# A change to a kernel

A Trainium2 kernel in Tile for eight cores. Each change is traced through the code before it is run; then its result is given, and at the end why.

## The inputs

From the reference program:

~~~python
kernel_name = 'mk_conv_preact_d2_conv_nchw256_0dce19'
~~~

The reference program's inputs, by name, type and shape, before any split over the cores:

~~~text
x: bfloat16 [16, 256, 64, 64]
L0_conv_W_qkv: bfloat16 [384, 256]
L0_conv_W_out: bfloat16 [256, 128]
L0_conv_b_out: bfloat16 [256]
L0_conv_g_norm: bfloat16 [256]
L0_conv_g_out: bfloat16 [256]
L1_conv_w_qkv: bfloat16 [768, 256]
L1_conv_w_dw: bfloat16 [768, 1, 5, 5]
L1_conv_w_pw: bfloat16 [96, 8, 8]
L1_conv_w_proj: bfloat16 [256, 512]
L1_conv_bn_gamma: bfloat16 [256]
L1_conv_bn_beta: bfloat16 [256]
L1_conv_bn_mean: bfloat16 [256]
L1_conv_bn_var: bfloat16 [256]
~~~

## The kernel

This version passes the check below. Parts that the changes do not touch are left out, as marked.

~~~python
import contextlib
import ml_dtypes
import numpy as np
import concourse.bass as bass
import concourse.tile as tile
from concourse import mybir
from concourse.libnrt import ArmIdentity
from concourse.kernels.custom_comms.operand import get_peer_info
DT = mybir.dt
BF = DT.bfloat16
F32 = DT.float32
AF = mybir.ActivationFunctionType
ALU = mybir.AluOpType
AX = mybir.AxisListType
POOL = mybir.EngineType.Pool
CORES = ("core_a", "core_b", "hbm")
GROUPS = [list(range(8))]
NIMG = 2
OUT_CHUNKS = 4
OUT_PX = 4096 // OUT_CHUNKS
STAGE = 546
FIRST_STORES = 8
def input_shard_spec():
    return {
        "x": (CORES, None, None, None),
        "L1_conv_w_dw": (CORES, None, None, None),
        "L1_conv_w_pw": (CORES, None, None),
    }
def _tap_selection():
    s = np.zeros((100, 2, 88, 32), np.float32)
    for half in range(2):
        for q in range(88):
            if q < 24:
                r, yo, xo = q // 8, (q % 8) // 4, q % 4
            else:
                r, yo, xo = (q - 24) // 16, (q - 24) % 16 // 4, q % 4
            for ys in range(2):
                for xs in range(4):
                    ky, kx = 2 * r + ys - yo, 4 * half + xs - xo
                    if 0 <= ky < 5 and 0 <= kx < 5:
                        for c in range(4):
                            s[c * 25 + ky * 5 + kx, half, q, c * 8 + ys * 4 + xs] = 1.0
    return s
def _block_mask(n):
    i = np.arange(128) // n
    return (i[:, None] == i[None, :]).astype(np.float32)
class Kernel:
    def __init__(self, tc, ins, outs):
        self.tc, self.nc, self.ins, self.out = tc, tc.nc, ins, outs[0]
        self.flip = 0
    def act(self, out, in_, func=AF.Copy, **kw):
        return self.nc.scalar.activation(out, in_, func, **kw)
    def evict_biased(self, out, in_, bias):
        self.flip ^= 1
        if self.flip:
            self.act(out, in_, AF.Identity, bias=bias)
        else:
            self.nc.vector.tensor_scalar(out, in_, bias, None, ALU.add)
    def transpose(self, out, in_):
        k = in_.shape[0]
        self.nc.tensor.transpose(out, in_, self.ident[0:k, 0:k])
    def column(self, pool, name, n):
        nc = self.nc
        t = pool.tile([128, n], BF, name=f"{name}_b")
        nc.scalar.dma_start(out=t[:], in_=self.ins[name][:].rearrange("(b p) -> p b", p=128))
        f = self.const.tile([128, n], F32, name=f"{name}_f")
        nc.vector.tensor_copy(f[:], t[:])
        return f
    def table(self, name, array, dtype=BF, pool=None, queue=None):
        nc = self.nc
        array = array.astype(ml_dtypes.bfloat16 if dtype == BF else np.float32)
        t = (pool or self.const).tile(list(array.shape), dtype, name=name)
        (queue or nc.scalar).dma_start(out=t[:], in_=nc.inline_tensor(array, name=name + "_src")[:, :])
        return t
    def constants(self):
        nc, const = self.nc, self.const
        self.ident = self.table("ident", np.eye(128))
        self.mean8 = self.table("mean8", _block_mask(8) / 8.0, F32)
        self.ones = const.tile([128, 128], BF, name="ones")
        nc.vector.memset(self.ones[:], 1.0)
        self.eps = const.tile([128, 3], F32, name="eps")
        for i, e in enumerate((1e-5, 1e-12, 1e-15)):
            nc.vector.memset(self.eps[:, i : i + 1], e)
    def late_constants(self):
        self.mask32 = self.table("mask32", _block_mask(32) * 32.0**-0.5, F32)
        self.mask8 = self.table("mask8", _block_mask(8), F32)
        xs = np.arange(128) % 4
        self.edge = self.table("edge", np.where(np.arange(128) < 64, xs >= 2, xs < 2)[:, None], F32)
    def rsqrt(self, out, in_, eps_col, tmp):
        self.act(tmp, in_, AF.Ln, bias=self.eps[:, eps_col : eps_col + 1])
        self.act(out, tmp, AF.Exp, scale=-0.5)
    def conv_weights(self, setup):
        nc, tc, ins = self.nc, self.tc, self.ins
        dw = setup.tile([12, 200], BF, name="dw")
        nc.scalar.dma_start(out=dw[:], in_=ins["L1_conv_w_dw"][:, :, :, :].rearrange("(g c) u a b -> g (c u a b)", g=12))
        pw = setup.tile([96, 8], BF, name="pw")
        nc.scalar.dma_start(out=pw[:], in_=ins["L1_conv_w_pw"][:, :, :].rearrange("g o c -> (g o) c"))
        rep = self.table("rep", np.tile(np.repeat(np.eye(8), 8, 1), (1, 2)), pool=setup)
        sel = self.table("sel", _tap_selection().reshape(100, 5632), pool=setup)
        sel = sel[:].rearrange("k (a b c) -> k a b c", a=2, b=88)
        dwT = setup.tile([100, 2, 12], BF, name="dwT")
        for hf in range(2):
            pt = self.ps_a.tile([128, 1024], BF, name="psa")
            self.transpose(pt[0:100, 0:12], dw[:, 100 * hf : 100 * hf + 100])
            nc.vector.tensor_copy(dwT[:, hf, :], pt[0:100, 0:12])
        pwT = setup.tile([8, 96], BF, name="pwT")
        pt = self.ps_a.tile([128, 1024], BF, name="psa")
        self.transpose(pt[0:8, 0:96], pw[:])
        nc.vector.tensor_copy(pwT[:], pt[0:8, 0:96])
        pr = self.ps_b.tile([128, 512], F32, name="psb")
        nc.tensor.matmul(pr[:, 0:96], rep[:], pwT[:], start=True, stop=True)
        pwr = setup.tile([128, 12, 8], BF, name="pwr")
        nc.vector.tensor_copy(pwr[:], pr[:, 0:96].rearrange("p (g o) -> p g o", g=12))
        ps = self.ps_a.tile([128, 512], F32, name="psa")
        taps = dwT[:].rearrange("k f (h t) -> k f t h", t=3)
        for q in range(88):
            for half in range(2):
                for hf in range(2):
                    rows = ps[64 * half + 32 * hf : 64 * half + 32 * hf + 32]
                    if q < 24:
                        o, i = rows[:, 8 * q : 8 * q + 8], taps[:, hf, 1:3, :]
                    else:
                        o, i = rows[:, 96 + 4 * q : 100 + 4 * q], taps[:, hf, 0, :]
                    nc.tensor.matmul(o, sel[:, half, q, :], i, start=True, stop=True, tile_position=(0, 64 * half + 32 * hf))
        bkv = setup.tile([128, 2, 4, 24], BF, name="bkv")
        nc.vector.tensor_copy(bkv[:], ps[:, 0:192].rearrange("p (q t h) -> p t h q", t=2, h=4))
        bq = setup.tile([128, 4, 64], BF, name="bq")
        nc.vector.tensor_copy(bq[:], ps[:, 192:448].rearrange("p (q h) -> p h q", h=4))
        wl = setup.tile([128, 3584], BF, name="wl")
        pwv = pwr[:].rearrange("p (h t) o -> p t h o", t=3)
        for t in range(3):
            for h in range(4):
                if t:
                    at = 768 * (t - 1) + 192 * h
                    o = wl[:, at : at + 192].rearrange("p (q o) -> p q o", o=8)
                    i0 = bkv[:, t - 1, h, :].unsqueeze(2).to_broadcast([128, 24, 8])
                    i1 = pwv[:, t, h, :].unsqueeze(1).to_broadcast([128, 24, 8])
                else:
                    o = wl[:, 1536 + 512 * h : 2048 + 512 * h].rearrange("p (r o x) -> p r o x", r=4, o=8)
                    i0 = bq[:, h, :].rearrange("p (r x) -> p r x", r=4).unsqueeze(2).to_broadcast([128, 4, 8, 16])
                    i1 = pwv[:, t, h, :].unsqueeze(1).unsqueeze(3).to_broadcast([128, 4, 8, 16])
                nc.vector.tensor_tensor(o, i0, i1, ALU.mult)
        self.wd = self.dram.tile([128, 8, 3584], BF, name="wd")
        gather = contextlib.ExitStack()
        cc = gather.enter_context(tc.collective(replica_groups=GROUPS, shared_outs=[self.wd[:]], sems=1))
        inc = cc.remote_dma_broadcast_einops(
            self.wd[:], wl[:], remote_sem=cc.sems[0], repeat="R p f -> S p R f"
        )
        def finish():
            cc.wait_inc(cc.sems[0], inc, acquire=[self.wd[:]])
            gather.close()
        return finish
    def weights0(self, setup):
        nc, ins, const, V = self.nc, self.ins, self.const, self.nc.vector
        self.w0 = const.tile([128, 2, 384], BF, name="w0")
        nat = setup.tile([128, 3, 256], BF, name="nat0")
        nc.sync.dma_start(out=nat[:], in_=ins["L0_conv_W_qkv"][:, :].rearrange("(b p) c -> p b c", p=128))
        g_norm = self.column(setup, "L0_conv_g_norm", 2)
        gn16 = const.tile([128, 2], F32, name="gn16")
        V.tensor_scalar(gn16[:], g_norm[:], 16.0, None, ALU.mult)
        for cb in range(2):
            pt = self.ps_a.tile([128, 1024], BF, name="psa")
            for b in range(3):
                self.transpose(pt[:, 128 * b : 128 * b + 128], nat[:, b, 128 * cb : 128 * cb + 128])
            V.tensor_scalar(self.w0[:, cb, :], pt[:, 0:384], gn16[:, cb : cb + 1], None, ALU.mult)
        g_out = self.column(setup, "L0_conv_g_out", 2)
        b_out = self.column(setup, "L0_conv_b_out", 2)
        self.g16 = const.tile([128, 2], F32, name="g16")
        V.tensor_scalar(self.g16[:], g_out[:], 16.0, None, ALU.mult)
        self.b_out = b_out
        self.bg = const.tile([128, 2], F32, name="bg")
        V.tensor_tensor(self.bg[:], b_out[:], self.g16[:], ALU.mult)
        self.wo = const.tile([128, 256], BF, name="wo")
        nat = setup.tile([128, 2, 128], BF, name="nat1")
        nc.sync.dma_start(out=nat[:], in_=ins["L0_conv_W_out"][:, :].rearrange("(b p) c -> p b c", p=128))
        pt = self.ps_a.tile([128, 1024], BF, name="psa")
        for b in range(2):
            self.transpose(pt[:, 128 * b : 128 * b + 128], nat[:, b, :])
        V.tensor_copy(self.wo[:], pt[:, 0:256])
    def weights1(self, setup):
        nc, ins, const, V = self.nc, self.ins, self.const, self.nc.vector
        gamma = self.column(setup, "L1_conv_bn_gamma", 2)
        beta = self.column(setup, "L1_conv_bn_beta", 2)
        mean = self.column(setup, "L1_conv_bn_mean", 2)
        var = self.column(setup, "L1_conv_bn_var", 2)
        tmp = const.tile([128, 2], F32, name="bntmp")
        inv = const.tile([128, 2], F32, name="bninv")
        self.rsqrt(inv[:], var[:], 0, tmp[:])
        V.tensor_tensor(inv[:], inv[:], gamma[:], ALU.mult)
        self.bnb = const.tile([128, 2], F32, name="bnb")
        V.tensor_tensor(tmp[:], mean[:], inv[:], ALU.mult)
        V.tensor_tensor(self.bnb[:], beta[:], tmp[:], ALU.subtract)
        self.w1 = const.tile([128, 2, 3, 2, 128], BF, name="w1")
        nat = setup.tile([128, 6, 256], BF, name="nat2")
        nc.sync.dma_start(out=nat[:], in_=ins["L1_conv_w_qkv"][:, :].rearrange("(b p) c -> p b c", p=128))
        for cb in range(2):
            pt = self.ps_a.tile([128, 1024], BF, name="psa")
# ... lines 198 to 202 left out
        self.wp = const.tile([128, 4, 256], BF, name="wp")
        nat = setup.tile([128, 2, 512], BF, name="nat3")
# ... lines 205 to 207 left out
        pt = self.ps_a.tile([128, 1024], BF, name="psa")
        for blk in range(4):
# ... lines 210 to 213 left out
    def group_norm(self, src, ring, spare=None):
        nc, V = self.nc, self.nc.vector
        st = self.small.tile([128, 2, 8, 6], F32, name="bnst" + ring)
        mv = self.small.tile([128, 2, 2], F32, name="bnmv" + ring)
        sq = self.small.tile([128, 2], F32, name="gnsq" + ring)
        n = 2 if spare is None else 1
        for cb in range(n):
            for c in range(8):
                V.bn_stats(st[:, cb, c, :], src[:, cb, 512 * c : 512 * c + 512])
            V.bn_aggr(mv[:, cb, :], st[:, cb, :, :])
        V.tensor_tensor(sq[:, 0:n], mv[:, 0:n, 0], mv[:, 0:n, 0], ALU.mult)
        V.tensor_tensor(mv[:, 0:n, 1], mv[:, 0:n, 1], sq[:, 0:n], ALU.add)
        if spare is not None:
            sums = self.small.tile([128, 2, 2], F32, name="gnsums")
            for half in range(2):
                xh = src[:, 1, 2048 * half : 2048 * half + 2048]
                self.act(spare[:, 0:2048], xh, AF.Copy, accum_out=sums[:, half, 0:1])
                self.act(spare[:, 2048:4096], xh, AF.Square, accum_out=sums[:, half, 1:2])
            V.tensor_tensor(mv[:, 1, :], sums[:, 0, :], sums[:, 1, :], ALU.add)
            V.tensor_scalar(mv[:, 1, :], mv[:, 1, :], 1.0 / 4096, None, ALU.mult)
        ps = (self.ps_b if ring == "psb" else self.ps_a).tile([128, 512], F32, name=ring)
        nc.tensor.matmul(ps[:, 0:4], self.mean8[:], mv[:].rearrange("p a b -> p (a b)"), start=True, stop=True)
        g = self.small.tile([128, 2, 2], F32, name="gng" + ring)
        V.tensor_copy(g[:].rearrange("p a b -> p (a b)"), ps[:, 0:4])
        V.tensor_tensor(sq[:], g[:, :, 0], g[:, :, 0], ALU.mult)
        V.tensor_tensor(sq[:], g[:, :, 1], sq[:], ALU.subtract)
        V.tensor_scalar(sq[:], sq[:], 0.0, None, ALU.max)
        rstd = self.small.tile([128, 2], F32, name="gnrstd" + ring)
        nb = self.small.tile([128, 2], F32, name="gnnb" + ring)
        tmp = self.small.tile([128, 2], F32, name="gntmp" + ring)
        self.rsqrt(rstd[:], sq[:], 0, tmp[:])
        V.tensor_tensor(nb[:], g[:, :, 0], rstd[:], ALU.mult)
        V.tensor_scalar(nb[:], nb[:], -1.0, None, ALU.mult)
        return rstd, nb
    def load(self, img, X):
        nc = self.nc
        xin = self.ins["x"][img].rearrange("(cb p) h w -> p cb (h w)", p=128)
        for cb in range(2):
            for k in range(2):
                nc.sync.dma_start(out=X[:, cb, 2048 * k : 2048 * k + 2048], in_=xin[:, cb, 2048 * k : 2048 * k + 2048])
    def sum_squares(self, ps, t0, sq):
        for k in range(4):
            for cb in range(2):
                self.nc.tensor.matmul(
                    ps[:, t0 + k : t0 + k + 1],
                    sq[:, cb, 128 * k : 128 * k + 128],
                    self.ones[:, 0:1],
                    start=cb == 0,
                    stop=cb == 1,
                )
    def layer0(self, img, X):
        nc, V, T = self.nc, self.nc.vector, self.nc.tensor
        xin = self.ins["x"][img].rearrange("(cb p) h w -> p cb (h w)", p=128)
        qT = self.l0.tile([128, 4096], BF, name="qT")
# ... lines 268 to 272 left out
        ssq = self.ps_q.tile([128, 512], F32, name="psq")
        lnq = self.small.tile([128, 32], F32, name="lnq")
        iv = self.small.tile([128, 32], F32, name="ivq", bufs=2)
        for c in range(8):
            xc = X[:, :, 512 * c : 512 * c + 512]
            sq = self.l0.tile([128, 2, 512], BF, name="sq", bufs=2)
# ... lines 279 to 284 left out
        KV = self.l0.tile([128, 32, 258], BF, name="KV")
        V.memset(KV[:, :, 256:258], 1.0)
        for t4 in range(8):
            psq = self.ps_q.tile([128, 512], F32, name="psq")
            for pr in range(2):
                ps = self.ps_b.tile([128, 512], F32, name="psb")
# ... lines 291 to 299 left out
            mx = self.small.tile([128, 16], F32, name="qmx", bufs=2)
            V.tensor_reduce(mx[:], qv, AX.X, ALU.max)
            qs = self.l0.tile([128, 512], F32, name="qs")[:].rearrange("p (a b) -> p a b", b=32)
            V.tensor_tensor(qs, qv, mx[:].unsqueeze(2).to_broadcast([128, 16, 32]), ALU.subtract)
            eq = self.l0.tile([128, 512], BF, name="eq", bufs=2)[:].rearrange("p (a b) -> p a b", b=32)
# ... lines 305 to 312 left out
            sm = self.small.tile([128, 16], F32, name="qsum", bufs=2)
            V.tensor_reduce(sm[:], eq, AX.X, ALU.add)
            rs = self.small.tile([128, 16], F32, name="qrec", bufs=2)
            V.reciprocal(rs[:], sm[:])
            nc.gpsimd.tensor_tensor(eq, eq, rs[:].unsqueeze(2).to_broadcast([128, 16, 32]), ALU.mult)
            pt = self.ps_b.tile([128, 1024], BF, name="psb")
# ... lines 319 to 321 left out
        K = KV[:, :, 0:128]
        mt = self.l0.tile([128, 8, 128], BF, name="sq", bufs=2)
# ... lines 324 to 330 left out
        pt = self.ps_b.tile([128, 1024], BF, name="psb")
        self.transpose(pt[:, 0:128], mt[:, 0, :])
        km = self.small.tile([128, 1], F32, name="km")
        V.tensor_reduce(km[:], pt[:, 0:128], AX.X, ALU.max)
        dg = self.small.tile([128, 128], BF, name="kdiag")
        V.tensor_scalar(dg[:], self.ident[:], km[:, 0:1], None, ALU.mult)
        ps = self.ps_b.tile([128, 512], F32, name="psb")
        T.matmul(ps[:, 0:128], self.ones[:], dg[:], start=True, stop=True)
        mb = self.small.tile([128, 128], BF, name="kmb")
# ... lines 340 to 342 left out
        ctx = self.ps_q.tile([128, 512], F32, name="psq")
        for t in range(32):
            T.matmul(ctx[:, 0:129], KV[:, t, 0:128], KV[:, t, 128:257], start=t == 0, stop=t == 31)
        rd = self.small.tile([128, 1], F32, name="krec")
        V.reciprocal(rd[:], ctx[:, 128:129])
        cn = self.small.tile([128, 128], BF, name="ctxn")
        V.scalar_tensor_tensor(cn[:], ctx[:, 0:128], rd[:, 0:1], self.mask32[:], ALU.mult, ALU.mult)
        pt = self.ps_b.tile([128, 1024], BF, name="psb")
        self.transpose(pt[:, 0:128], cn[:])
        ct = self.small.tile([128, 128], BF, name="ctxT")
        V.tensor_copy(ct[:], pt[:, 0:128])
        ps = self.ps_b.tile([128, 512], F32, name="psb")
        T.matmul(ps[:, 0:256], ct[:], self.wo[:], start=True, stop=True)
        Mt = self.small.tile([128, 256], BF, name="Mt")
        V.tensor_copy(Mt[:], ps[:, 0:256])
        for c in range(8):
            sl = slice(512 * c, 512 * c + 512)
            xr = self.l0.tile([128, 2, 512], BF, name="xr", bufs=2)
            nc.sync.dma_start(out=xr[:], in_=xin[:, :, sl])
            og = self.l0.tile([128, 2, 512], BF, name="og", bufs=2)
            s2 = self.l0.tile([128, 2, 512], BF, name="sq", bufs=2)
            for ob in range(2):
                ps = self.ps_b.tile([128, 512], F32, name="psb")
                T.matmul(ps[:], Mt[:, 128 * ob : 128 * ob + 128], qT[:, sl], start=True, stop=True)
                self.act(s2[:, ob, :], ps[:], AF.Square, bias=self.b_out[:, ob : ob + 1])
                V.tensor_scalar(og[:, ob, :], ps[:], self.g16[:, ob : ob + 1], self.bg[:, ob : ob + 1], ALU.mult, ALU.add)
            ssq = self.ps_q.tile([128, 512], F32, name="psq")
            self.sum_squares(ssq, 0, s2)
            ln = self.small.tile([128, 4], F32, name="lno", bufs=2)
            iv = self.small.tile([128, 4], BF, name="ivo", bufs=2)
            self.rsqrt(iv[:], ssq[:, 0:4], 1, ln[:])
            ps = self.ps_b.tile([128, 512], F32, name="psb")
            for k in range(4):
                T.matmul(
                    ps[:, 128 * k : 128 * k + 128],
                    iv[:, k : k + 1].to_broadcast([128, 128]),
                    self.ident[:],
                    start=True,
                    stop=True,
                )
            ivb = self.l0.tile([128, 512], BF, name="eq", bufs=2)
            self.act(ivb[:], ps[:])
            for ob in range(2):
                V.tensor_tensor(og[:, ob, :], og[:, ob, :], ivb[:], ALU.mult)
                (V, nc.gpsimd)[ob].tensor_tensor(X[:, ob, sl], og[:, ob, :], xr[:, ob, :], ALU.add)
    def kv_weights(self, blk, Tk, Tv):
        nc, V, T = self.nc, self.nc.vector, self.nc.tensor
        acc = self.ps_c.tile([128, 512], F32, name="acc")
        for i in range(32):
            T.matmul(acc[:, 0:129], Tk[:, i, :], Tv[:, i, 0:129], start=i == 0, stop=i == 31)
        kv = self.small.tile([128, 128], BF, name="kvB")
        V.tensor_tensor(kv[:], acc[:, 0:128], self.mask8[:], ALU.mult)
        ks = self.small.tile([128, 1], F32, name="ksum")
        V.tensor_copy(ks[:], acc[:, 128:129])
        D = self.small.tile([128, 128], BF, name=f"D{blk}")
        V.tensor_scalar(D[:], self.mask8[:], ks[:, 0:1], None, ALU.mult)
        pt = self.ps_a.tile([128, 1024], BF, name="psa")
        self.transpose(pt[:, 0:128], kv[:])
        kt = self.small.tile([128, 128], BF, name="kvT")
        V.tensor_copy(kt[:], pt[:, 0:128])
        ps = self.ps_a.tile([128, 512], F32, name="psa")
        T.matmul(ps[:, 0:256], kt[:], self.wp[:, blk, :], start=True, stop=True)
        Fw = self.small.tile([128, 256], BF, name=f"F{blk}")
        V.tensor_copy(Fw[:], ps[:, 0:256])
        self.D[blk], self.F[blk] = D, Fw
    def normalise_q(self, blk):
        nc, V, T = self.nc, self.nc.vector, self.nc.tensor
        q = self.Q[blk]
        for c in range(8):
            sl = slice(512 * c, 512 * c + 512)
            ps = self.ps_a.tile([128, 512], F32, name="psa")
            T.matmul(ps[:], self.D[blk][:], q[:, sl], start=True, stop=True)
            self.act(ps[:], ps[:], AF.Ln, bias=self.eps[:, 2:3])
            r = self.l1.tile([128, 512], BF, name="r1", bufs=2)
            self.act(r[:], ps[:], AF.Exp, scale=-1.0)
            V.tensor_tensor(q[:, sl], q[:, sl], r[:], ALU.mult)
    def project(self, X, t, u):
        nc, T = self.nc, self.nc.tensor
        st = self.st[self.st_turn]
        self.st_turn ^= 1
        xv = X[:].rearrange("p cb (i y j x) -> p cb y x i j", i=32, y=2, j=16, x=4)
        for y in range(2):
            for x in range(4):
                ps = self.ps_a.tile([128, 512], F32, name="psa")
                for cb in range(2):
                    T.matmul(ps[:], self.w1n[:, cb, t, u, :], xv[:, cb, y, x], start=cb == 0, stop=cb == 1)
                ph, base = self.phase(y, x)
                self.evict_biased(st[:, ph, base : base + 512], ps[:], self.qkvb[:, 2 * t + u : 2 * t + u + 1])
        return st
    def phase(self, y, x):
        return 4 * y + (x + 2) % 4, 17 if x >= 2 else 16
    def pixel_major(self, st, dst, relu):
        for y in range(2):
            for xp in range(2):
                pt = self.ps_a.tile([128, 1024], BF, name="psa")
                for k in range(8):
                    ph, base = self.phase(y, 2 * xp + k // 4)
                    lo = base + 128 * (k % 4)
                    self.transpose(pt[:, 128 * k : 128 * k + 128], st[:, ph, lo : lo + 128])
                n = 8 * (2 * y + xp)
                src = pt[:].rearrange("p (a b) -> p a b", a=8)
                if relu:
                    self.nc.vector.tensor_scalar(dst[:, n : n + 8, 0:128], src, 0.0, None, ALU.max)
                else:
                    self.nc.vector.tensor_copy(dst[:, n : n + 8, 0:128], src)
    def windows(self, st, part):
        nc = self.nc
        G = self.l1.tile([128, 8, 544], BF, name="G", bufs=3)
        for k in range(8):
            src = st[64 * part + 8 * k : 64 * part + 8 * k + 8]
            self.last_dma = nc.sync.dma_start(out=G[0:64, k, :], in_=src[:, :, 0:544])
            nc.gpsimd.dma_start(out=G[64:128, k, :], in_=src[:, :, 1:545])
        for half in range(2):
            p = slice(64 * half, 64 * half + 64)
            edge = G[p].rearrange("p k (i j) -> p k i j", j=16)[:, :, :, 15 * half]
            nc.gpsimd.tensor_scalar(edge, edge, self.edge[p, 0:1], None, ALU.mult)
        return G
    def conv(self, st, t, u, dst):
        nc, T = self.nc, self.nc.tensor
        for part in range(2):
            G = self.windows(st, part)
            self.drip()
            if t == 0:
                self.conv_q(G, u, part, dst)
                continue
            W = self.l1.tile([128, 2048], BF, name="W", bufs=2)
            r0 = 4 * u + 2 * part
            nc.sync.dma_start(
                out=W[:, 0:1536].rearrange("p (r f) -> p r f", r=2), in_=self.wd[:, r0 : r0 + 2, 768 * (t - 1) : 768 * t]
            )
            for m in range(4):
                ps = self.ps_a.tile([128, 512], F32, name="psa")
                for k in range(8):
                    for r in range(3):
                        lo = 16 * (8 * m + r)
                        T.matmul(
                            ps[:, 64 * k : 64 * k + 64],
                            G[:, k, lo : lo + 128],
                            W[:, 192 * k + 64 * r : 192 * k + 64 * r + 64],
                            start=r == 0,
                            stop=r == 2,
                        )
                o = dst[:, 8 * m : 8 * m + 8, 64 * part : 64 * part + 64].rearrange("p x (g o) -> p g x o", o=8)
                self.act(o, ps[:].rearrange("p (g x o) -> p g x o", g=8, o=8), AF.Relu if t == 1 else AF.Copy)
    def conv_q(self, G, u, part, dst):
        nc, T = self.nc, self.nc.tensor
        for quad in range(2):
            W = self.l1.tile([128, 2048], BF, name="W", bufs=2)
            nc.sync.dma_start(out=W[:], in_=self.wd[:, 4 * u + 2 * part + quad, 1536:3584])
            self.drip()
            qs = self.l1.tile([128, 4, 256], BF, name="qagg", bufs=2)
            for pr in range(2):
                ps = self.ps_a.tile([128, 512], F32, name="psa")
                for k in range(2):
                    kk = 2 * pr + k
                    rows = G[:, 4 * quad + kk, :].rearrange("p (i j) -> p i j", j=16)
                    for r in range(4):
                        T.matmul(
                            ps[:, 256 * k : 256 * k + 256],
                            W[:, 512 * kk + 128 * r : 512 * kk + 128 * r + 128],
                            rows[:, r : r + 31 : 2, :],
                            start=r == 0,
                            stop=r == 3,
                        )
                self.act(qs[:, 2 * pr : 2 * pr + 2, :].rearrange("p a b -> p (a b)"), ps[:], AF.Relu)
            g = 8 * part + 4 * quad
            for k in range(4):
                o = dst[8 * (g + k) : 8 * (g + k) + 8, :].rearrange("o (x f) -> o x f", x=16)
                nc.gpsimd.dma_start(out=o, in_=qs[:, k, :])
    def layer1(self, img, X, meanwhile):
        nc, V, T = self.nc, self.nc.vector, self.nc.tensor
        rstd, nb = self.group_norm(X, "psa")
        nbb = self.small.tile([128, 2], BF, name="nbb")
        V.tensor_copy(nbb[:], nb[:])
        self.w1n = self.l1.tile([128, 2, 3, 2, 128], BF, name="w1n", bufs=2)
        for cb in range(2):
            V.tensor_scalar(self.w1n[:, cb], self.w1[:, cb], rstd[:, cb : cb + 1], None, ALU.mult)
        ps = self.ps_a.tile([128, 512], F32, name="psa")
        for b in range(6):
            for cb in range(2):
                T.matmul(ps[:, b : b + 1], self.w1[:, cb, b // 2, b % 2, :], nbb[:, cb : cb + 1], start=cb == 0, stop=cb == 1)
        self.qkvb = self.small.tile([128, 6], F32, name="qkvb", bufs=2)
        V.tensor_copy(self.qkvb[:], ps[:, 0:6])
        self.Q = [self.l1.tile([128, 4096], BF, name=f"Q{b}") for b in range(4)]
        self.D, self.F = {}, {}
        Tk, Tv = self.pm
        for u in range(2):
            stk = self.project(X, 1, u)
            self.pixel_major(stk, Tk, True)
            stv = self.project(X, 2, u)
            self.pixel_major(stv, Tv, False)
            self.kv_weights(u, Tk, Tv)
            stq = self.project(X, 0, u)
            self.conv(stk, 1, u, Tk)
            if img and u == 0:
                meanwhile()
                self.pending = list(self.first_stores(self.first_y))
            for y in range(2):
                for x in range(4):
                    ph, base = self.phase(y, x)
                    o = self.Q[u][:, 512 * (4 * y + x) : 512 * (4 * y + x) + 512]
                    V.tensor_scalar(o, stq[:, ph, base : base + 512], 0.0, None, ALU.max)
            self.conv(stv, 2, u, Tv)
            self.conv(stq, 0, u, self.Q[2 + u])
            self.normalise_q(u)
            self.kv_weights(2 + u, Tk, Tv)
            self.normalise_q(2 + u)
            if u == 0 and not img:
                meanwhile()
    def project_out(self, img, X):
        nc, V, T = self.nc, self.nc.vector, self.nc.tensor
        if img:
            y = self.l0.tile([128, 32, 258], BF, name="KV")[:].rearrange("p a b -> p (a b)")[:, 0:8192]
            y = y.rearrange("p (c o x) -> p o c x", c=OUT_CHUNKS, o=2)
        else:
            y = X[:].rearrange("p o (c x) -> p o c x", c=OUT_CHUNKS)
        for one in self.pending:
            self.store(*one, behind=self.last_dma)
        self.pending = []
        for c in range(OUT_CHUNKS):
            for s in range(OUT_PX // 512):
                for ob in range(2):
                    ps = self.ps_a.tile([128, 512], F32, name="psa")
                    for pr in range(4):
                        i = (c * OUT_PX + s * 512) // 128 + pr
                        for blk in range(4):
                            Q = self.Q[blk][:]
                            if blk < 2:
                                rhs = Q.rearrange("p (y x i j) -> p i y j x", y=2, x=4, i=32)[:, i]
                            else:
                                rhs = Q.rearrange("p (h y x i j) -> p i h y j x", h=2, y=2, x=4, i=16)[:, i // 2, i % 2]
                            T.matmul(
                                ps[:, 128 * pr : 128 * pr + 128],
                                self.F[blk][:, 128 * ob : 128 * ob + 128],
                                rhs,
                                start=blk == 0,
                                stop=blk == 3,
                            )
                    px = c * OUT_PX + s * 512
                    V.scalar_tensor_tensor(
                        y[:, ob, c, s * 512 : s * 512 + 512], ps[:], self.bnb[:, ob : ob + 1], X[:, ob, px : px + 512], ALU.add, ALU.add
                    )
            if img:
                self.deliver(1 + c, y[:, :, c], True)
                px = slice(c * OUT_PX, (c + 1) * OUT_PX)
                for ob in range(2):
                    self.store(self.out_view(1, ob)[0][:, px], y[:, ob, c])
                    self.store(self.out_view(1, ob)[1:8][:, :, px], self.rd[1 + c][1:8, :, ob, :])
        if not img:
            self.first_y = X[:]
            self.deliver(0, X[:], False)
    def deliver(self, n, y, wait):
        tc, cc = self.tc, self.cc
        rd, sem = self.rd[n], cc.sems[n]
        for arm in tc.SwitchCoreId([POOL], n=128):
            rank = arm.logical % 8
            base = arm.logical - rank
            if rank:
                to = get_peer_info(arm.pa, self.pa[base])
                cc.remote_dma(
                    rd[rank],
                    y,
                    remote_sem=sem,
                    pid=to.peer_pid,
                    routing_id=to.peer_routing_id,
                    dma_engine_mask=to.peer_dma_mask,
                )
            else:
                if n == 0:
                    to = get_peer_info(arm.pa, arm.pa)
# ... lines 613 to 620 left out
                    )
                    cc.wait_inc(own, bin(to.peer_dma_mask).count("1"), acquire=[self.own[:]])
                if wait:
                    self.arrive(arm, n)
    def arrive(self, arm, n):
        base = arm.logical - arm.logical % 8
        total = sum(bin(get_peer_info(self.pa[base + r], arm.pa).peer_dma_mask).count("1") for r in range(1, 8))
        self.cc.wait_inc(self.cc.sems[n], total, acquire=[self.rd[n][:]])
    def await_first(self):
        for arm in self.tc.SwitchCoreId([POOL], n=128):
            if arm.logical % 8 == 0:
                self.arrive(arm, 0)
    def out_view(self, img, ob):
        return self.out[:, :, :, :].rearrange("(r m) (o p) h w -> m o r p (h w)", m=NIMG, o=2)[img, ob]
    def store(self, out, in_, behind=None):
        one = self.nc.sync.dma_start(out=out, in_=in_, cond=self.is0)
        if behind is not None:
            order = mybir.DependencyInfo(mybir.DependencyClass.NoSync, mybir.DependencyReason.DATA)
            self.tc.add_manual_dep(one.ins, behind.ins.name, order, reason="store after the relayout")
    def first_stores(self, y):
        n = 4096 // FIRST_STORES
        for c in range(FIRST_STORES):
            px = slice(n * c, n * c + n)
            for ob in range(2):
                yield self.out_view(0, ob)[1:8][:, :, px], self.rd[0][1:8, :, ob, px]
        for ob in range(2):
            yield self.out_view(0, ob)[0], y[:, ob]
    def drip(self):
        if self.pending:
            self.store(*self.pending.pop(0), behind=self.last_dma)
    def run(self):
# ... lines 652 to 655 left out
        with (
            nc.allow_low_precision(reason="bf16 activations"),
            tc.tile_pool(name="dram", bufs=1, space=bass.MemoryType.DRAM) as self.dram,
# ... lines 659 to 666 left out
        ):
            self.rd = [self.dram.tile([8, 128, 2, 4096], BF, name="rd0")]
            self.rd += [self.dram.tile([8, 128, 2, OUT_PX], BF, name=f"rd{n + 1}") for n in range(OUT_CHUNKS)]
            self.own = self.dram.tile([128, 16], BF, name="own")
            xs = [xbuf.tile([128, 2, 4096], BF, name=f"X{i}") for i in range(NIMG)]
# ... lines 672 to 682 left out
            with (
                tc.sbuf_pool(name="l1", bufs=1, reuse_waits="tile") as self.l1,
                tc.collective(
                    replica_groups=GROUPS,
# ... lines 687 to 689 left out
            ):
                self.st = [self.l1.tile([128, 8, STAGE], BF, name=f"st{i}") for i in range(2)]
                self.st_turn = 0
                self.pm = (self.l1.tile([128, 32, 128], BF, name="Tk"), self.l1.tile([128, 32, 130], BF, name="Tv"))
# ... lines 694 to 698 left out
                self.project_out(0, xs[0])
                self.layer1(1, xs[1], self.await_first)
                self.project_out(1, xs[1])
def kernel(tc, ins, outs):
    Kernel(tc, ins, outs).run()
~~~

## The check

Each version is built for the chip and then run in the instruction-level simulator with its race detector on. The run must end, and the outputs must be finite and agree with the reference within bounds. A version can fail by a data race, a semaphore race, a deadlock, NaN or inf, wrong values, a read of memory that it has not written, or a refusal by the build. The simulator fills memory that was never written with NaN and refuses most reads of bytes that still belong to an earlier tile. Tile gives a tile its slot at its first write; tiles of one tag take their slots in the order in which the code first writes them, while other ready work may be reordered; a deadlock over slots is found when the kernel is built. The race detector takes semaphore waits and drains, with what follows from them, as order. Queue order serves between TensorE's matmuls and transposes, except in the row-tile case below; on another engine it does not order a compute instruction's write after an earlier compute instruction's read, whatever the distance. It also counts as data races, when nothing orders them, two engines on one PSUM bank and 32-partition quadrant, reads included; two matmuls from different row tiles of one tiling mode into one bank and quadrant; and two Pool instructions in which different Q7 cores both read or both write the same 16 partitions, the cores being counted from each operand's start partition. A wait on an engine's compute instruction covers its earlier compute instructions. Most reads of SBUF or PSUM bytes last written under another tensor's name are refused, padding included.

## Change 1, to the kernel above

~~~diff
--- before.py
+++ after.py
@@ -27,13 +27,10 @@
         "L1_conv_w_pw": (CORES, None, None),
     }
 def _tap_selection():
-    s = np.zeros((100, 2, 88, 32), np.float32)
+    s = np.zeros((100, 2, 24, 32), np.float32)
     for half in range(2):
-        for q in range(88):
-            if q < 24:
-                r, yo, xo = q // 8, (q % 8) // 4, q % 4
-            else:
-                r, yo, xo = (q - 24) // 16, (q - 24) % 16 // 4, q % 4
+        for q in range(24):
+            r, yo, xo = q // 8, (q % 8) // 4, q % 4
             for ys in range(2):
                 for xs in range(4):
                     ky, kx = 2 * r + ys - yo, 4 * half + xs - xo
@@ -85,7 +82,11 @@
         self.mask32 = self.table("mask32", _block_mask(32) * 32.0**-0.5, F32)
         self.mask8 = self.table("mask8", _block_mask(8), F32)
         xs = np.arange(128) % 4
-        self.edge = self.table("edge", np.where(np.arange(128) < 64, xs >= 2, xs < 2)[:, None], F32)
+        self.edge = self.table("edge", np.stack([xs >= 2, xs < 2], 1), F32)
+        head = np.arange(128) // 8
+        pick = head[:, None] == np.arange(32)[None, :]
+        self.pick = self.table("pick", pick, F32)
+        self.spread = self.table("spread", np.tile(pick.T, (4, 1)))
     def rsqrt(self, out, in_, eps_col, tmp):
         self.act(tmp, in_, AF.Ln, bias=self.eps[:, eps_col : eps_col + 1])
         self.act(out, tmp, AF.Exp, scale=-0.5)
@@ -96,8 +97,8 @@
         pw = setup.tile([96, 8], BF, name="pw")
         nc.scalar.dma_start(out=pw[:], in_=ins["L1_conv_w_pw"][:, :, :].rearrange("g o c -> (g o) c"))
         rep = self.table("rep", np.tile(np.repeat(np.eye(8), 8, 1), (1, 2)), pool=setup)
-        sel = self.table("sel", _tap_selection().reshape(100, 5632), pool=setup)
-        sel = sel[:].rearrange("k (a b c) -> k a b c", a=2, b=88)
+        sel = self.table("sel", _tap_selection().reshape(100, 1536), pool=setup)
+        sel = sel[:].rearrange("k (a b c) -> k a b c", a=2, b=24)
         dwT = setup.tile([100, 2, 12], BF, name="dwT")
         for hf in range(2):
             pt = self.ps_a.tile([128, 1024], BF, name="psa")
@@ -113,38 +114,46 @@
         nc.vector.tensor_copy(pwr[:], pr[:, 0:96].rearrange("p (g o) -> p g o", g=12))
         ps = self.ps_a.tile([128, 512], F32, name="psa")
         taps = dwT[:].rearrange("k f (h t) -> k f t h", t=3)
-        for q in range(88):
+        for q in range(24):
             for half in range(2):
                 for hf in range(2):
-                    rows = ps[64 * half + 32 * hf : 64 * half + 32 * hf + 32]
-                    if q < 24:
-                        o, i = rows[:, 8 * q : 8 * q + 8], taps[:, hf, 1:3, :]
-                    else:
-                        o, i = rows[:, 96 + 4 * q : 100 + 4 * q], taps[:, hf, 0, :]
-                    nc.tensor.matmul(o, sel[:, half, q, :], i, start=True, stop=True, tile_position=(0, 64 * half + 32 * hf))
-        bkv = setup.tile([128, 2, 4, 24], BF, name="bkv")
-        nc.vector.tensor_copy(bkv[:], ps[:, 0:192].rearrange("p (q t h) -> p t h q", t=2, h=4))
-        bq = setup.tile([128, 4, 64], BF, name="bq")
-        nc.vector.tensor_copy(bq[:], ps[:, 192:448].rearrange("p (q h) -> p h q", h=4))
-        wl = setup.tile([128, 3584], BF, name="wl")
+                    row = 64 * half + 32 * hf
+                    nc.tensor.matmul(
+                        ps[row : row + 32, 12 * q : 12 * q + 12],
+                        sel[:, half, q, :],
+                        taps[:, hf],
+                        start=True,
+                        stop=True,
+                        tile_position=(0, row),
+                    )
+        band = setup.tile([128, 3, 4, 24], BF, name="band")
+        for t in range(3):
+            nc.vector.tensor_copy(band[:, t], ps[:, 0:288].rearrange("p (q t h) -> p t h q", t=3, h=4)[:, t])
+        wl = setup.tile([128, 3, 4, 192], BF, name="wl")
         pwv = pwr[:].rearrange("p (h t) o -> p t h o", t=3)
         for t in range(3):
             for h in range(4):
                 if t:
-                    at = 768 * (t - 1) + 192 * h
-                    o = wl[:, at : at + 192].rearrange("p (q o) -> p q o", o=8)
-                    i0 = bkv[:, t - 1, h, :].unsqueeze(2).to_broadcast([128, 24, 8])
-                    i1 = pwv[:, t, h, :].unsqueeze(1).to_broadcast([128, 24, 8])
+                    o = wl[:, t, h].rearrange("p (q o) -> p q o", o=8)
+                    i0 = band[:, t, h].unsqueeze(2).to_broadcast([128, 24, 8])
+                    i1 = pwv[:, t, h].unsqueeze(1).to_broadcast([128, 24, 8])
                 else:
-                    o = wl[:, 1536 + 512 * h : 2048 + 512 * h].rearrange("p (r o x) -> p r o x", r=4, o=8)
-                    i0 = bq[:, h, :].rearrange("p (r x) -> p r x", r=4).unsqueeze(2).to_broadcast([128, 4, 8, 16])
-                    i1 = pwv[:, t, h, :].unsqueeze(1).unsqueeze(3).to_broadcast([128, 4, 8, 16])
+                    o = wl[:, t, h].rearrange("p (r o x) -> p r o x", r=3, o=8)
+                    i0 = band[:, t, h].rearrange("p (r x) -> p r x", r=3).unsqueeze(2).to_broadcast([128, 3, 8, 8])
+                    i1 = pwv[:, t, h].unsqueeze(1).unsqueeze(3).to_broadcast([128, 3, 8, 8])
                 nc.vector.tensor_tensor(o, i0, i1, ALU.mult)
-        self.wd = self.dram.tile([128, 8, 3584], BF, name="wd")
+        wp = setup.tile([128, 6, 2, 192], BF, name="wpair")
+        for half in range(2):
+            for e in range(2):
+                nc.sync.dma_start(
+                    out=wp[64 * e : 64 * e + 64, :, half, :],
+                    in_=wl[64 * half : 64 * half + 64].rearrange("p t (g e) f -> p (t g) e f", e=2)[:, :, e],
+                )
+        self.wd = self.dram.tile([128, 8, 2304], BF, name="wd")
         gather = contextlib.ExitStack()
         cc = gather.enter_context(tc.collective(replica_groups=GROUPS, shared_outs=[self.wd[:]], sems=1))
         inc = cc.remote_dma_broadcast_einops(
-            self.wd[:], wl[:], remote_sem=cc.sems[0], repeat="R p f -> S p R f"
+            self.wd[:], wp[:].rearrange("p a b f -> p (a b f)"), remote_sem=cc.sems[0], repeat="R p f -> S p R f"
         )
         def finish():
             cc.wait_inc(cc.sems[0], inc, acquire=[self.wd[:]])
@@ -394,8 +403,8 @@
         V.tensor_tensor(kv[:], acc[:, 0:128], self.mask8[:], ALU.mult)
         ks = self.small.tile([128, 1], F32, name="ksum")
         V.tensor_copy(ks[:], acc[:, 128:129])
-        D = self.small.tile([128, 128], BF, name=f"D{blk}")
-        V.tensor_scalar(D[:], self.mask8[:], ks[:, 0:1], None, ALU.mult)
+        D = self.small.tile([128, 32], BF, name=f"D{blk}")
+        V.tensor_scalar(D[:], self.pick[:], ks[:, 0:1], None, ALU.mult)
         pt = self.ps_a.tile([128, 1024], BF, name="psa")
         self.transpose(pt[:, 0:128], kv[:])
         kt = self.small.tile([128, 128], BF, name="kvT")
@@ -408,14 +417,23 @@
     def normalise_q(self, blk):
         nc, V, T = self.nc, self.nc.vector, self.nc.tensor
         q = self.Q[blk]
-        for c in range(8):
-            sl = slice(512 * c, 512 * c + 512)
+        for half in range(2):
             ps = self.ps_a.tile([128, 512], F32, name="psa")
-            T.matmul(ps[:], self.D[blk][:], q[:, sl], start=True, stop=True)
+            for j in range(4):
+                px = 2048 * half + 512 * j
+                T.matmul(
+                    ps[32 * j : 32 * j + 32, :], self.D[blk][:], q[:, px : px + 512], start=True, stop=True, tile_position=(0, 32 * j)
+                )
             self.act(ps[:], ps[:], AF.Ln, bias=self.eps[:, 2:3])
             r = self.l1.tile([128, 512], BF, name="r1", bufs=2)
             self.act(r[:], ps[:], AF.Exp, scale=-1.0)
-            V.tensor_tensor(q[:, sl], q[:, sl], r[:], ALU.mult)
+            for j in range(4):
+                px = 2048 * half + 512 * j
+                pr = self.ps_a.tile([128, 512], F32, name="psa")
+                T.matmul(
+                    pr[:], self.spread[32 * j : 32 * j + 32, :], r[32 * j : 32 * j + 32, :], start=True, stop=True, tile_position=(32 * j, 0)
+                )
+                V.tensor_tensor(q[:, px : px + 512], q[:, px : px + 512], pr[:], ALU.mult)
     def project(self, X, t, u):
         nc, T = self.nc, self.nc.tensor
         st = self.st[self.st_turn]
@@ -447,68 +465,69 @@
                     self.nc.vector.tensor_copy(dst[:, n : n + 8, 0:128], src)
     def windows(self, st, part):
         nc = self.nc
-        G = self.l1.tile([128, 8, 544], BF, name="G", bufs=3)
-        for k in range(8):
-            src = st[64 * part + 8 * k : 64 * part + 8 * k + 8]
-            self.last_dma = nc.sync.dma_start(out=G[0:64, k, :], in_=src[:, :, 0:544])
-            nc.gpsimd.dma_start(out=G[64:128, k, :], in_=src[:, :, 1:545])
+        G = self.l1.tile([128, 2, 4, STAGE], BF, name="G", bufs=3)
+        for k in range(4):
+            src = st[64 * part + 16 * k : 64 * part + 16 * k + 16]
+            self.last_dma = nc.sync.dma_start(out=G[:, 0, k, :], in_=src)
+        nc.gpsimd.tensor_copy(G[:, 1, :, 0:544], G[:, 0, :, 1:545])
         for half in range(2):
-            p = slice(64 * half, 64 * half + 64)
-            edge = G[p].rearrange("p k (i j) -> p k i j", j=16)[:, :, :, 15 * half]
-            nc.gpsimd.tensor_scalar(edge, edge, self.edge[p, 0:1], None, ALU.mult)
+            edge = G[:, half, :, 0:544].rearrange("p k (i j) -> p k i j", j=16)[:, :, :, 15 * half]
+            nc.gpsimd.tensor_scalar(edge, edge, self.edge[:, half : half + 1], None, ALU.mult)
         return G
     def conv(self, st, t, u, dst):
         nc, T = self.nc, self.nc.tensor
+        steps = [(half, r) for half in range(2) for r in range(3)]
         for part in range(2):
+            W = self.l1.tile([128, 1536], BF, name="W", bufs=2)
+            r0 = 4 * u + 2 * part
+            nc.sync.dma_start(
+                out=W[:].rearrange("p (r f) -> p r f", r=2), in_=self.wd[:, r0 : r0 + 2, 768 * t : 768 * t + 768]
+            )
             G = self.windows(st, part)
             self.drip()
-            if t == 0:
-                self.conv_q(G, u, part, dst)
-                continue
-            W = self.l1.tile([128, 2048], BF, name="W", bufs=2)
-            r0 = 4 * u + 2 * part
-            nc.sync.dma_start(
-                out=W[:, 0:1536].rearrange("p (r f) -> p r f", r=2), in_=self.wd[:, r0 : r0 + 2, 768 * (t - 1) : 768 * t]
-            )
-            for m in range(4):
-                ps = self.ps_a.tile([128, 512], F32, name="psa")
-                for k in range(8):
-                    for r in range(3):
-                        lo = 16 * (8 * m + r)
-                        T.matmul(
-                            ps[:, 64 * k : 64 * k + 64],
-                            G[:, k, lo : lo + 128],
-                            W[:, 192 * k + 64 * r : 192 * k + 64 * r + 64],
-                            start=r == 0,
-                            stop=r == 2,
-                        )
-                o = dst[:, 8 * m : 8 * m + 8, 64 * part : 64 * part + 64].rearrange("p x (g o) -> p g x o", o=8)
-                self.act(o, ps[:].rearrange("p (g x o) -> p g x o", g=8, o=8), AF.Relu if t == 1 else AF.Copy)
-    def conv_q(self, G, u, part, dst):
-        nc, T = self.nc, self.nc.tensor
-        for quad in range(2):
-            W = self.l1.tile([128, 2048], BF, name="W", bufs=2)
-            nc.sync.dma_start(out=W[:], in_=self.wd[:, 4 * u + 2 * part + quad, 1536:3584])
-            self.drip()
-            qs = self.l1.tile([128, 4, 256], BF, name="qagg", bufs=2)
-            for pr in range(2):
-                ps = self.ps_a.tile([128, 512], F32, name="psa")
-                for k in range(2):
-                    kk = 2 * pr + k
-                    rows = G[:, 4 * quad + kk, :].rearrange("p (i j) -> p i j", j=16)
-                    for r in range(4):
-                        T.matmul(
-                            ps[:, 256 * k : 256 * k + 256],
-                            W[:, 512 * kk + 128 * r : 512 * kk + 128 * r + 128],
-                            rows[:, r : r + 31 : 2, :],
-                            start=r == 0,
-                            stop=r == 3,
-                        )
-                self.act(qs[:, 2 * pr : 2 * pr + 2, :].rearrange("p a b -> p (a b)"), ps[:], AF.Relu)
-            g = 8 * part + 4 * quad
-            for k in range(4):
-                o = dst[8 * (g + k) : 8 * (g + k) + 8, :].rearrange("o (x f) -> o x f", x=16)
-                nc.gpsimd.dma_start(out=o, in_=qs[:, k, :])
+            W = W[:].rearrange("p (g b r f) -> p g b r f", g=4, b=2, r=3)
+            for pair in range(2):
+                ps = [self.ps_a.tile([128, 512], F32, name="psa") for _ in range(2)]
+                if t == 0:
+                    for n, (half, r) in enumerate(steps):
+                        for pl in range(2):
+                            for e in range(2):
+                                rows = slice(64 * e, 64 * e + 64)
+                                T.matmul(
+                                    ps[e][64 * pl : 64 * pl + 64, :],
+                                    W[rows, 2 * pair + pl, half, r, :],
+                                    G[rows, half, 2 * pair + pl, 16 * r : 16 * r + 512],
+                                    start=n == 0,
+                                    stop=n == 5,
+                                    tile_position=(64 * e, 64 * pl),
+                                )
+                    qs = self.l1.tile([128, 2, 512], BF, name="qagg", bufs=2)
+                    for e in range(2):
+                        self.act(qs[:, e, :], ps[e][:], AF.Relu)
+                        for pl in range(2):
+                            h = 8 * part + 2 * (2 * pair + pl) + e
+                            nc.gpsimd.dma_start(
+                                out=dst[8 * h : 8 * h + 8, :].rearrange("o (x f) -> o x f", x=8), in_=qs[64 * pl : 64 * pl + 64, e, :]
+                            )
+                    continue
+                for m in range(2):
+                    for k in range(4):
+                        for n, (half, r) in enumerate(steps):
+                            lo = 16 * (8 * (2 * pair + m) + r)
+                            for e in range(2):
+                                rows = slice(64 * e, 64 * e + 64)
+                                T.matmul(
+                                    ps[e][:].rearrange("p (m x g o) -> p m x g o", m=2, x=8, g=4)[:, m, :, k, :],
+                                    G[rows, half, k, lo : lo + 128],
+                                    W[rows, k, half, r, :],
+                                    start=n == 0,
+                                    stop=n == 5,
+                                    tile_position=(64 * e, 0),
+                                )
+                for e in range(2):
+                    o = dst[:, 16 * pair : 16 * pair + 16, 64 * part : 64 * part + 64]
+                    o = o.rearrange("p x (g e o) -> p x g e o", g=4, e=2)[:, :, :, e, :]
+                    self.act(o, ps[e][:].rearrange("p (x g o) -> p x g o", x=16, g=4), AF.Relu if t == 1 else AF.Copy)
     def layer1(self, img, X, meanwhile):
         nc, V, T = self.nc, self.nc.vector, self.nc.tensor
         rstd, nb = self.group_norm(X, "psa")
@@ -567,10 +586,7 @@
                         i = (c * OUT_PX + s * 512) // 128 + pr
                         for blk in range(4):
                             Q = self.Q[blk][:]
-                            if blk < 2:
-                                rhs = Q.rearrange("p (y x i j) -> p i y j x", y=2, x=4, i=32)[:, i]
-                            else:
-                                rhs = Q.rearrange("p (h y x i j) -> p i h y j x", h=2, y=2, x=4, i=16)[:, i // 2, i % 2]
+                            rhs = Q.rearrange("p (y x i j) -> p i y j x", y=2, x=4, i=32)[:, i]
                             T.matmul(
                                 ps[:, 128 * pr : 128 * pr + 128],
                                 self.F[blk][:, 128 * ob : 128 * ob + 128],
~~~

### Trace

1. Hunks in order.
- `_tap_selection`: 88 taps become 24.
- `late_constants`: `edge` becomes [128,2]; new `pick` [128,32] F32 and `spread` [128,128] BF.
- `sel` is reshaped to 1536 columns.
- `conv_weights`: psa columns `12*q`; new `band`, `wl` [128,3,4,192], `wpair` through four DMAs; `wd` rows are 2304 long.
- `kv_weights`: `D` becomes [128,32].
- `normalise_q`: column-tiled sums, row-tiled spread matmuls, new `pr` tiles of tag psa.
- `windows`: `G` [128,2,4,546], four DMAs, a Pool copy, edges on all partitions.
- `conv`: two psa tiles per pair, row tiles at 0 and 64; `conv_q` is removed.
- `project_out`: one Q layout for all blocks.

2. Tap matmuls. q=0 writes columns 0:12 and q=23 writes 276:288, on rows 0, 32, 64, 96. All sit in row tile 0, each with `start=True, stop=True`, so nothing accumulates. The `band` copy reads 0:288 over 128 partitions, all written. Column order is (q, t, h), from `taps[:, hf]` as (t, h). Partition = 64·half + 32·hf + 8·c + 4·ys + xs, so channel = 4·hf + c. q = 8r + 4yo + xo. The t=0 `wl` layout (r, o, x) makes the lhsT column 8·o + (4yo+xo).

3. `wpair`. For e and half, the source is `wl` partitions 64·half.., free index `(t g)`, e, with h = 2g+e. The destination is partitions 64·e.., slot `(t g)`, half. Four DMAs fill 128 × 6 × 2 × 192 = 2304 per partition, matching `wd`. Both sides take partitions from dim 0 only. Per rank and t there are 768 elements ordered (g, half, r, 64). `W` loads ranks r0, r0+1, giving g = 2·rank_local + g2, b = half. For u=1, part=1: ranks 6, 7; t=2 reads 1536:2304, the end of the row. Head in block = 8·part + 2g + e, which equals `h = 8 * part + 2 * (2 * pair + pl) + e`.

4. `windows` DMA. Source is 16 partitions × 8 × 546; destination is 128 × 546; both hold 69888 elements. Destination partition = 8·(source partition) + phase = 64·e + 8·c + phase, with head 2k+e, which agrees with step 3. Does the DMA read unwritten bytes? The old code read `st` columns 0:545; the new one also reads column 545. `project` writes only 16:528 or 17:529, so the padding comes from `run`, lines 694 to 698, which are left out. `STAGE` = 546 is the tile width; whether column 545 is initialised cannot be read from the printed lines.

5. Pool copy against the edge masks. `tensor_copy(G[:, 1, :, 0:544], G[:, 0, :, 1:545])` reads half 0. The half-0 mask then writes columns 0, 16, … 528 of half 0, and the copy reads columns 16 … 528 among them. The copy is written first, so Tile records a write-after-read dependency and half 1 gets unmasked data, as the old second DMA gave. All operands start at partition 0, so core k handles partitions 16k.. in both instructions and no two cores share 16 partitions. The masks are xs≥2 at j=0 for half 0 and xs<2 at j=15 for half 1, with xs = partition % 4 = phase % 4, the old values. `G[:, 1, :, 544:546]` is never written; the highest reads are 32+512 = 544 (t=0) and 16·(24+2)+128 = 544, both exclusive ends.

6. t=0 matmuls. `ps[e]` is written only from row tile 64·e, and the two tiles are live together, so they hold different banks. Inside one bank pl=0 and pl=1 both use `start=n == 0`, interleaved. The Trainium skill, PSUM — Partial Sum Buffer, states that the first matmul clears the bits only on the quadrants it writes: pl=0 covers quadrants 0-1, pl=1 covers 2-3, so the groups are independent. Output is [64, 512] = (o, yx) × (i, j). The DMA from `qs[64*pl : 64*pl+64, e, :]` lands as channel o, columns (yx, i, j), the same layout `project_out` now uses for every block. Over part, pair, pl and e, h runs 0..15, so all 128 rows are written.

7. t=1,2 matmuls. For each (m, k) the six steps finish before the next group's start; the two e groups are in different banks. A later start clears bits only, and finished sums stay. The output columns are m·256 + 32·x + 8·k + o, with runs of 8 fp32. The rhs `W[rows, k, half, r, :]` is ordered (q%8, o), matching (x, o). `lo` = 16·(8·(2pair+m)+r) reproduces the old m = 0..3. The eviction maps (m x) to `dst` rows 16·pair.., and columns 64·part + 16g + 8e + o. Source and destination are both [128,16,4,8].

8. Does slot reuse put two row tiles on one bank unordered? If pair 1's `ps[0]` takes the bank of pair 0's `ps[1]`, the slot is released only after the ScalarE eviction, which itself waited on those matmuls. That chain of semaphores orders them. Two live psa tiles need at least two slots; the `ps_a` pool line in `run` is left out. With one slot, `ps[1]` would wait for the eviction of `ps[0]`.

9. `normalise_q`. `D[p, h] = pick · ksum` is nonzero for h = p//8 < 16. The sums land in quadrant j, rows 32j+h, all from row tile 0. Rows 16..31 of each quadrant are 0. There `Ln` with bias 1e-15 gives −34.5 and `Exp` gives 1e15, finite in bf16. `spread` rows 16..31 are zero, so they add 0·1e15 = 0. `spread[32j+h, m]` = (m//8 == h) gives each channel its head's reciprocal. Operands start at partition 32j, matching `tile_position=(32 * j, 0)`. Each j has its own `pr` tile, and reuse passes through the VectorE multiply, so different row tiles are ordered as in step 8. The multiply has one PSUM input and one SBUF input. `ps` is released after `Exp`, before any `pr` is needed.

10. Space and removed waits. `G` grows from 8704 to 8736 bytes per buffer, `W` shrinks from 4096 to 3072, `D` and `sel` shrink; `spread` and `pick` add 384 bytes. `W` is now loaded before the windows and still reads `wd` after `finish`. Removing `conv_q` drops `drip` calls: for image 1 there are ten left against 18 pending stores. `project_out` flushes the rest before overwriting anything they read, since image 1 writes into `KV`.

11. Forecast. Indices, layouts and accumulation groups agree throughout the printed lines, and no fault is certain. The riskiest new access is the pair of row tiles writing PSUM at once, closed by `ps = [self.ps_a.tile(...) for _ in range(2)]`, which gives each its own bank. Next is the read of `st` column 545, whose writer is not printed; then the psa slot count. The version is expected to pass.

Verdict before the run: it passes the check (chance of passing: 66 in 100).

### Result

The version passed the check.

## Why change 1 passed

A near version read memory that it had not written, or went out of bounds:

~~~text
concourse.bass_interp.WorkerFailure: Worker process crashed during simulation: 1 (exit code 1), 2 (exit code 1), 3 (exit code 1), 4 (exit code 1), 5 (exit code 1), 6 (exit code 1), 7 (exit code 1), 8 (exit code 1)
Worker 1 raised RuntimeError: Attempt to read data for sbuf tensor G_1546 (id: 195) accessed memory that's partially uninitialized
(The other workers' errors are in this exception's `raised`, and on stderr.)
~~~

From that version to this one:

~~~diff
--- before.py
+++ after.py
@@ -466,11 +466,11 @@
     def windows(self, st, part):
         nc = self.nc
-        G = self.l1.tile([128, 2, 4, 544], BF, name="G", bufs=3)
+        G = self.l1.tile([128, 2, 4, STAGE], BF, name="G", bufs=3)
         for k in range(4):
             src = st[64 * part + 16 * k : 64 * part + 16 * k + 16]
-            self.last_dma = nc.sync.dma_start(out=G[:, 0, k, :], in_=src[:, :, 0:544])
-        nc.gpsimd.tensor_copy(G[:, 1, :, 0:543], G[:, 0, :, 1:544])
+            self.last_dma = nc.sync.dma_start(out=G[:, 0, k, :], in_=src)
+        nc.gpsimd.tensor_copy(G[:, 1, :, 0:544], G[:, 0, :, 1:545])
         for half in range(2):
-            edge = G[:, half].rearrange("p k (i j) -> p k i j", j=16)[:, :, 0:34, 15 * half]
+            edge = G[:, half, :, 0:544].rearrange("p k (i j) -> p k i j", j=16)[:, :, :, 15 * half]
             nc.gpsimd.tensor_scalar(edge, edge, self.edge[:, half : half + 1], None, ALU.mult)
         return G
~~~

The place most easily broken is the shifted window `G[:, 1]`. Only the Pool copy fills it, since the half-1 mask merely rewrites in place what it has just read, and its readers reach column 543. The half-1 mask takes j = 15 of 34 rows of 16, up to 16·33 + 15 = 543. The matmuls end at 32 + 512 = 544 (t = 0) and 16·26 + 128 = 544, both exclusive.

`tensor_copy(G[:, 1, :, 0:544], G[:, 0, :, 1:545])` writes columns 0 to 543. Its source column 544 exists because `G` is `STAGE` = 546 wide and the DMA moves whole rows with `in_=src`. Columns 544 and 545 of half 1 stay unwritten and unread.

The near version had `G` 544 wide and copied `0:543` from `1:544`, which left column 543 of half 1 unwritten when it is first read. The message names `G_1546` as "partially uninitialized" but names no instruction. The first reader is likely the in-place `tensor_scalar(edge, edge, ...)` for half 1, which comes before the matmuls.

The rule comes from the message: a read like this one of `G`, which covers unwritten bytes, is refused. In the kernel before the change, the second DMA, from `src[:, :, 1:545]`, filled all 544 shifted columns. The chip was not run.

The trace in hindsight. Step 5 decided it by setting the copy's `0:544` against reads ending at 544. It counted only the matmul reads and omitted the half-1 mask's read of column 543, which the same copy covers. Step 11 ranked the row tiles, `st` column 545 and the psa slot count as the risks, not this edge of `G`.

Three steps rested on left-out lines: step 4 (padding of `st`), step 8 (slots of `ps_a`) and step 10 (`wd` read after `finish`). For the simulator, the pass settles that the read of column 545 is accepted and that the `W` load raises no race.

To carry over. When a shifted copy on chip replaces a second shifted load, find the last column that each reader of the shifted tile touches, in-place masks included. Check that the copy writes that column and that the source tile holds the one beyond it.
